# A change to a kernel

A Trainium2 kernel in raw Bass for eight cores. Each change is traced through the code before it is run; then its result is given, and at the end why.

## The inputs

From the reference program:

~~~python
kernel_name = 'mk_sandwich_d1_jaxref_1024_50769d'
def setup_inputs(seed: int = 0):
    np.random.seed(seed)
    _w = jnp.asarray
    def _L0_attn_setup():
        import jax, jax.numpy as jnp
        import numpy as np
        DIM = 1024
        HEADS = 16
        HEAD_DIM = DIM // HEADS
        SCALE = HEAD_DIM ** (-0.5)
        key = jax.random.key(seed)
        ks = jax.random.split(key, 6)
        B, N = (2, 2048)
        s = DIM ** (-0.5)
        return {'x': jax.random.normal(ks[0], (B, N, DIM), dtype=jnp.float32), 'Wq': jax.random.normal(ks[1], (DIM, DIM), dtype=jnp.float32) * s, 'Wk': jax.random.normal(ks[2], (DIM, DIM), dtype=jnp.float32) * s, 'Wv': jax.random.normal(ks[3], (DIM, DIM), dtype=jnp.float32) * s, 'Wo': jax.random.normal(ks[4], (DIM, DIM), dtype=jnp.float32) * s, 'bo': jnp.zeros((DIM,), dtype=jnp.float32)}
    _L0_attn_in = _L0_attn_setup()
    def _L0_ffn_setup():
        import jax, jax.numpy as jnp
        import numpy as np
        D_IN, D_HID = (1024, 4096)
        def _ternary(key, shape):
            return jax.random.randint(key, shape, -1, 2).astype(jnp.float32)
        def _tlin(x, w, s):
            return jnp.einsum('bsi,oi->bso', x, w) * s
        key = jax.random.key(seed)
        ks = jax.random.split(key, 12)
        inv = lambda fan: 1.0 / np.sqrt(fan).astype(np.float32)
        return {'x': jax.random.normal(ks[0], (4, 2048, D_IN), dtype=jnp.float32), 'w1_w': _ternary(ks[1], (D_HID, D_IN)), 'w1_s': jax.random.uniform(ks[2], (D_HID,), dtype=jnp.float32) * inv(D_IN), 'w2_w': _ternary(ks[3], (D_HID, D_IN)), 'w2_s': jax.random.uniform(ks[4], (D_HID,), dtype=jnp.float32) * inv(D_IN), 'h1_w': _ternary(ks[5], (D_HID, D_HID)), 'h1_s': jax.random.uniform(ks[6], (D_HID,), dtype=jnp.float32) * inv(D_HID), 'h2_w': _ternary(ks[7], (D_HID, D_HID)), 'h2_s': jax.random.uniform(ks[8], (D_HID,), dtype=jnp.float32) * inv(D_HID), 'w3_w': _ternary(ks[9], (D_IN, D_HID)), 'w3_s': jax.random.uniform(ks[10], (D_IN,), dtype=jnp.float32) * inv(D_HID)}
    _L0_ffn_in = _L0_ffn_setup()
    _d = {
        "L0_attn_x": _L0_attn_in["x"],
        "L0_attn_Wq": _L0_attn_in["Wq"],
        "L0_attn_Wk": _L0_attn_in["Wk"],
        "L0_attn_Wv": _L0_attn_in["Wv"],
        "L0_attn_Wo": _L0_attn_in["Wo"],
        "L0_attn_bo": _L0_attn_in["bo"],
        "L0_ffn_w1_w": _L0_ffn_in["w1_w"],
        "L0_ffn_w1_s": _L0_ffn_in["w1_s"],
        "L0_ffn_w2_w": _L0_ffn_in["w2_w"],
        "L0_ffn_w2_s": _L0_ffn_in["w2_s"],
        "L0_ffn_h1_w": _L0_ffn_in["h1_w"],
        "L0_ffn_h1_s": _L0_ffn_in["h1_s"],
        "L0_ffn_h2_w": _L0_ffn_in["h2_w"],
        "L0_ffn_h2_s": _L0_ffn_in["h2_s"],
        "L0_ffn_w3_w": _L0_ffn_in["w3_w"],
        "L0_ffn_w3_s": _L0_ffn_in["w3_s"],
    }
    _x0 = _d["L0_attn_x"]
    _d["L0_attn_x"] = jax.random.normal(jax.random.fold_in(jax.random.key(seed), 1), (8, 4096, 1024), dtype=_x0.dtype)
    del _x0
    return _d
~~~

## The kernel

This version passes the check below. Parts that the changes do not touch are left out, as marked.

~~~python
import numpy as np
import contextlib
import concourse.bass as bass
import concourse.mybir as mybir
from concourse.bass_utils import run_bass_kernel_spmd
F32 = mybir.dt.float32
BF16 = mybir.dt.bfloat16
AF = mybir.ActivationFunctionType
ALU = mybir.AluOpType
AX = mybir.AxisListType.X
D = 1024
DC = 8
HID = 4096
HC = 32
NP = 8
NG = 8
# ... lines 17 to 37 left out
    what, _ = step_kind(i)
# ... lines 39 to 44 left out
STEP_NO = {ki: n for n, ki in enumerate(STEPS)}
def w_index(i):
    what, n = step_kind(i)
# ... lines 48 to 68 left out
BACK_OF = {n if what == "conv" else w_index(STEPS[n][1]): m
           for m, (what, n) in enumerate(RING) if BACK[m]}
# ... lines 71 to 78 left out
def slots(k, i):
    if k < NG:
        return [k * 128 + s for s in range(slots_until(i - 1), slots_until(i))]
    if k == NG and i < 2:
        return [NG * 128 + i]
# ... lines 84 to 104 stand in the diff
    dram = lambda n, sh, dt=F32, kind="ExternalInput": nc.dram_tensor(n, sh, dt, kind=kind).ap()
    xS = dram("xS", [NG, 128, DC * 512])
    wvH = dram("wvH", [2, 128, DC * 512])
    wkq = dram("wkq", [NP, 128, 2 * DC * 128])
    woF = dram("woF", [DC, 128, D])
# ... lines 110 to 114 left out
    outT = dram("outT", [D, S], kind="ExternalOutput")
    wB = dram("wB", [WIDX, 128, 2048], BF16, kind="Internal")
    woB = dram("woB", [4, 128, 2048], BF16, kind="Internal")
    kD = dram("kD", [NP, 128, S], BF16, kind="Internal")
    qD = dram("qD", [NP, 128, S], BF16, kind="Internal")
    vD = dram("vD", [NP, 128, S], BF16, kind="Internal")
# ... lines 121 to 123 left out
    with ctx:
        sb = lambda n, sh, dt=F32: ctx.enter_context(nc.sbuf_tensor(n, sh, dt))
        sem = lambda n: ctx.enter_context(nc.semaphore(n))
        ones_b = sb("ones_b", [128, 128], BF16)
        ones_f = sb("ones_f", [128, 128], F32)
# ... lines 129 to 132 left out
        bo_sb = sb("bo_sb", [128, DC], F32)
        bo_c = sb("bo_c", [128, DC], F32)
        bsum = sb("bsum", [128, 2], F32)
        w1s_sb = sb("w1s_sb", [128, HC], F32)
        w2s_sb = sb("w2s_sb", [128, HC], F32)
# ... lines 138 to 140 left out
        w1h = sb("w1h", [128, HC], F32)
        w12h = sb("w12h", [128, HC], F32)
        negM = sb("negM", [128, NP * NG], F32)
# ... lines 144 to 150 left out
        kT = [sb(f"kT{i}", [128, S], BF16) for i in range(2)]
        vT = [sb(f"vT{i}", [128, S], BF16) for i in range(2)]
        qT = [sb(f"qT{i}", [128, 512], BF16) for i in range(2)]
# ... lines 154 to 158 left out
        att = [sb(f"att{i}", [128, 512], BF16) for i in range(NP)]
        lnb = sb("lnb", [128, 6 * 512], F32)
        LN = lambda i: lnb[:, 512 * i:512 * (i + 1)]
        psum = ctx.enter_context(nc.psum_tensor("psum", [128, 4096], F32))
        PB = lambda b: psum[:, 512 * b:512 * (b + 1)]
        actx = contextlib.ExitStack()
        sa = lambda n, sh, dt=F32: actx.enter_context(nc.sbuf_tensor(n, sh, dt))
        xn = sa("xn", [128, DC * S], BF16)
        XN = lambda c, a, b: xn[:, a // 512 * 4096 + c * 512 + a % 512:][:, 0:b - a]
        wvS = [sa(f"wvS{i}", [128, DC * 512], BF16) for i in range(2)]
# ... lines 169 to 176 stand in the diff
        hB = sf("hB", [128, HC * 512], BF16)
        gB = sf("gB", [128, HC * 512], BF16)
# ... lines 179 to 185 left out
        d_const = sem("d_const")
        d_x = [sem(f"d_x{i}") for i in range(NG)]
        d_wv = [sem(f"d_wv{i}") for i in range(2)]
        d_wkq = [sem(f"d_wkq{i}") for i in range(2)]
        d_wof = sem("d_wof"); d_wos = sem("d_wos")
# ... lines 191 to 197 stand in the diff
        d_wcb = [sem(f"d_wcb{i}") for i in range(NRING)]
        d_ml = sem("d_ml")
# ... lines 200 to 203 left out
        v_set = sem("v_set"); v_cst = sem("v_cst"); t_bo = sem("t_bo"); v_bo = sem("v_bo")
        s_sq = sem("s_sq"); t_st = sem("t_st"); v_m = sem("v_m"); v_t1 = sem("v_t1")
# ... lines 206 to 212 stand in the diff
        t_sc = sem("t_sc"); s_exp = sem("s_exp"); t_pv = sem("t_pv"); v_acc = sem("v_acc")
        v_f2 = sem("v_f2"); v_f3 = sem("v_f3"); t_rs = sem("t_rs")
# ... lines 215 to 225 left out
        def fw(k, i):
            return STEP_NO[(k, i)] + 1
# ... lines 228 to 235 stand in the diff
                if count["bd"]:
# ... lines 237 to 242 stand in the diff
                    t.wait_ge(v_var, s - 1)
                t.wait_ge(d_x[s], 16)
                for c in range(DC):
                    x = XN(c, s * 512, s * 512 + 512)
                    t.matmul(PB(b), ones_b[:, :], x, start=(c == 0), stop=(c == DC - 1))
                    t.wait_ge(s_sq, s * DC + c + 1)
                    o = (s * DC + c) % 12 * 512
                    t.matmul(PB(b + 1), ones_b[:, :], pT[:, o:o + 512],
                             start=(c == 0), stop=(c == DC - 1)).then_inc(t_st, 1)
            def v_step(n):
                z, h, ch = PROJ_NO[("v", n)], n // 16, n % 16 * 2
                t.wait_ge(d_wv[h], 16)
                if n < 16:
                    t.wait_ge(v_xn, DC * (ch // 4 + 1))
                for e in range(2):
                    if z > 0:
                        t.wait_ge(s_ev, 2 * z - 1 + e)
                    for c in range(DC):
                        m = t.matmul(PB(5 + e), XN(c, (ch + e) * 128, (ch + e) * 128 + 128),
# ... lines 262 to 264 left out
            def kq_step(n):
                z, p, s = PROJ_NO[("kq", n)], n // 8, n % 8
                t.wait_ge(d_wkq[p % 2], 16 * (p // 2 + 1))
                for e in range(2):
                    if z > 0:
                        t.wait_ge(s_ev, 2 * z - 1 + e)
                    for c in range(DC):
                        o = (e * DC + c) * 128
                        m = t.matmul(PB(5 + e), wkqS[p % 2][:, o:o + 128],
                                     XN(c, s * 512, s * 512 + 512),
# ... lines 275 to 286 stand in the diff
            def bound(p):
                t.wait_ge(v_dg, 4 * (p + 1))
                bank7_free()
                t.matmul(psum[:, 3584:3616], ones_f[:, :], dg[:, :], start=True, stop=True,
                         skip_group_check=True).then_inc(t_bd, 1)
                count["bd"] += 1
            def pv(g):
                n, c = g // 16, g % 16
# ... lines 295 to 300 stand in the diff
                    first, last = c == 0 and j == 0, c == 15 and j == 1
                    t.matmul(psum[0:64, 2048:2560], v[:, kc:kc + 64], pT[:, o:o + 512],
                             start=first, stop=last, skip_group_check=True, tile_position=(0, 0))
                    m = t.matmul(psum[64:128, 2048:2560], v[:, kc + 64:kc + 128],
                                 pT[:, o + 512:o + 1024],
                                 start=first, stop=last, skip_group_check=True, tile_position=(0, 64))
                m.then_inc(t_pv, 1)
            def attention(g):
                n, c = g // 16, g % 16
                if c == 1 and n > 0:
                    t.wait_ge(v_f3, n)
                    bank7_free()
                    for i, part in enumerate((accH, accL)):
                        t.matmul(psum[0:64, 3584:4096], ones_b[:, 0:64], part[:, 0:512],
                                 start=(i == 0), stop=(i == 1), skip_group_check=True,
                                 tile_position=(0, 0))
                        m = t.matmul(psum[64:128, 3584:4096], ones_b[:, 0:64], part[:, 512:1024],
                                     start=(i == 0), stop=(i == 1), skip_group_check=True,
                                     tile_position=(0, 64))
# ... lines 320 to 327 stand in the diff
                        kc = (2 * c + j) * 128
                        t.matmul(PB(2 * j), kT[n % 2][0:64, kc:kc + 128], qT[n % 2][0:64, :],
                                 start=True, stop=True, skip_group_check=True, tile_position=(0, 0))
                        t.matmul(PB(2 * j + 1), kT[n % 2][64:128, kc:kc + 128], qT[n % 2][64:128, :],
                                 start=True, stop=True, skip_group_check=True,
# ... lines 333 to 335 left out
                elif c == 2:
                    pv(g - 2)
# ... lines 338 to 370 stand in the diff
                    else:
                        kq_step(n)
                for n in NORM.get(a, []):
# ... lines 374 to 379 stand in the diff
                wr = ring[m % NRING]
                W = lambda c: wr[:, c * 128:(c + 1) * 128]
                t.wait_ge((d_wc if CAST[m] else d_wr)[m % NRING], 16 * loads(m))
                g = k - 1
                if what == "w3":
# ... lines 385 to 390 left out
                    if half == 0:
                        if j == 2 or j >= 5 or (k == NG + 1 and j > 2):
                            t.wait_ge(s_o, 8 * gg + j - 1)
                        elif j in (3, 4):
                            t.wait_ge(v_pj, 8 * g + 4 + j)
                    for c in range(16):
                        mm = t.matmul(PB(5 + j % 2), W(c), H(16 * half + c),
                                      start=(half == 0 and c == 0), stop=(half == 1 and c == 15),
                                      skip_group_check=True)
                    mm.then_inc(t_fw, 1)
                elif what == "wo":
                    for e in range(2):
# ... lines 403 to 405 left out
                        if j < 2:
                            if k == 1:
                                t.wait_ge(s_ev, 2 * len(PROJ))
# ... lines 409 to 412 left out
                        for c in range(DC):
                            mm = t.matmul(PB(6 - j % 2), W(e * DC + c), att[c][:],
                                          start=(c == 0), stop=(c == DC - 1), skip_group_check=True)
                        mm.then_inc(t_wo if e == 0 else t_fw, 1)
                elif what == "w12":
# ... lines 418 to 423 left out
                    for c in range(DC):
                        if n == 0:
                            t.wait_ge(v_l2, 8 * g + c + 1)
                        mm = t.matmul(PB(5), W(c), ln2b[c][:], start=(c == 0), stop=(c == DC - 1),
                                      skip_group_check=True)
# ... lines 429 to 435 left out
                else:
# ... lines 437 to 450 left out
                    for c in range(16):
                        mm = t.matmul(PB(5 + j % 2), W(c), src(16 * half + c),
                                      start=(half == 0 and c == 0), stop=(half == 1 and c == 15),
                                      skip_group_check=True)
# ... lines 455 to 462 left out
            def result_sums(gg):
# ... lines 464 to 466 left out
                else:
                    t.wait_ge(v_v2, NG)
                    t.wait_ge(s_fl, NP * NG)
# ... lines 470 to 503 left out
        def scalar(s):
# ... lines 505 to 510 left out
            def squares(i):
                s.wait_ge(d_x[i], 16)
                for c in range(DC):
# ... lines 514 to 517 left out
                    s.activation(out=pT[:, o:o + 512], in_=XN(c, i * 512, i * 512 + 512),
                                 func=AF.Square).then_inc(s_sq, 1)
# ... lines 520 to 525 left out
            def v_step(n):
                z = PROJ_NO[("v", n)]
                if n >= 2:
                    s.wait_ge(d_vst[n % 2], 16 * (n // 2))
                dst = vt[n % 2].rearrange("p (r c o) -> p r c o", c=2, o=128)
                for e in range(2):
                    s.wait_ge(t_ev, 2 * z + 1 + e)
                    s.activation(out=dst[:, :, e, :],
                                 in_=PB(5 + e).rearrange("p (r o) -> p r o", o=128),
                                 func=AF.Copy).then_inc(s_ev, 1)
# ... lines 536 to 547 stand in the diff
                s.activation(out=bnd2[:], in_=bnd2[:], func=AF.Ln, bias=epsT[:, 0:1]).then_inc(s_bl, 1)
                s.wait_ge(s_bl, p + 1)
                s.activation(out=bnd2[:], in_=bnd2[:], func=AF.Exp, scale=0.5).then_inc(s_bx, 1)
            def attention(g):
                n, c = g // 16, g % 16
                if c == 1 and n > 0:
# ... lines 554 to 557 left out
                    s.activation(out=recT[:], in_=PB(7), func=AF.Ln).then_inc(s_fl, 1)
                    s.wait_ge(s_fl, n)
                    s.activation(out=recT[:], in_=recT[:], func=AF.Exp, scale=-1.0).then_inc(s_rec, 1)
                if n < NP * NG:
                    if now[0] == GELU:
                        use(EXPLN)
                    if c == 0 and n < NP:
                        s.wait_ge(v_neg, n + 1)
                    col = (n % 8) * NG + n // 8
                    for j in range(2):
# ... lines 568 to 572 left out
                        s.activation(out=pT[:, o:o + 1024], in_=psum[:, j * 1024:(j + 1) * 1024],
# ... lines 574 to 580 left out
            for i in range(8):
                if i + 2 < 8:
                    squares(i + 2)
                if i + 1 < 8:
                    rstd(i + 1)
# ... lines 586 to 597 stand in the diff
                    else:
                        kq_step(n)
                if a in BOUND:
                    bound(BOUND[a])
            def step(k, i):
                what, n = step_kind(i)
                g = k - 1
                if what == "w3" and n % 2 == 1:
                    j = n // 2
                    s.wait_ge(t_fw, fw(k, i))
                    s.activation(out=G1(j), in_=PB(5 + j % 2), func=AF.Copy,
                                 scale=w3s_sb[:, j:j + 1])
                    s.activation(out=G1(8 + j), in_=PB(5 + j % 2), func=AF.Square,
                                 scale=w3s_sb[:, j:j + 1]).then_inc(s_o, 1)
                elif what == "wo":
                    for e in range(2):
                        j = 2 * n + e
                        s.wait_ge(v_pj, 8 * g + j + 1)
                        s.activation(out=G1(24 + j), in_=G1(16 + j), func=AF.Square).then_inc(s_psq, 1)
                elif what == "w12":
# ... lines 618 to 623 left out
                    s.activation(out=TM(4 + n % 2), in_=PB(5), func=AF.Tanh,
                                 scale=w1h[:, n:n + 1]).then_inc(s_th, 1)
# ... lines 626 to 642 left out
            for k in range(1, NG + 2):
                g = k - 1
                for i in range(NSTEP if k <= NG else 20):
                    if has_step(k, i):
                        step(k, i)
                    if k <= NG:
                        if i == 10:
# ... lines 650 to 653 left out
                            s.activation(out=LN(2), in_=PB(7), func=AF.Ln, scale=1.0 / D,
# ... lines 655 to 670 left out
                    if k <= NG:
                        if 11 <= i <= 14:
                            for j in (2 * (i - 11), 2 * (i - 11) + 1):
                                s.wait_ge(v_x2, 8 * g + j + 1)
                                s.activation(out=G1(24 + j), in_=TM(j),
                                             func=AF.Square).then_inc(s_xsq, 1)
                        gelus(k, i)
            result_rstd(NG - 1)
        def vector(v):
            v.memset(ones_b[:], 1.0).then_inc(v_set, 1)
            v.memset(ones_f[:], 1.0).then_inc(v_set, 1)
# ... lines 682 to 686 left out
            v.memset(selB[64:128, :], 1.0).then_inc(v_set, 1)
            for i in range(4):
# ... lines 689 to 706 stand in the diff
                if s >= 2:
                    v.wait_ge(d_m[s % 2], 16 * (s // 2))
                    v.wait_ge(v_u, DC * (s - 1))
                v.tensor_scalar(out=m, in0=PB(b), scalar1=1.0 / D, scalar2=None,
                                op0=ALU.mult).then_inc(v_m, 1)
                v.wait_ge(v_m, s + 1)
                v.tensor_tensor(out=rr, in0=m, in1=m, op=ALU.mult).then_inc(v_t1, 1)
                v.wait_ge(v_t1, s + 1)
                v.scalar_tensor_tensor(out=rr, in0=PB(b + 1), scalar=1.0 / D, in1=rr,
                                       op0=ALU.mult, op1=ALU.subtract).then_inc(v_var, 1)
            def normalise(s):
                m, rr = LN(s % 2), LN(2 + s % 2)
                v.wait_ge(s_rr, s + 1)
                if s > 0:
                    v.wait_ge(v_xn, DC * s)
                v.tensor_tensor(out=LN(4), in0=m, in1=rr, op=ALU.mult).then_inc(v_mr, 1)
                for c in range(DC):
# ... lines 724 to 726 left out
                    if n >= 2:
                        v.wait_ge(v_xn, n - 1)
                    v.tensor_tensor(out=u, in0=x, in1=rr, op=ALU.mult).then_inc(v_u, 1)
                    if c % 2 == 1:
                        for e in range(2):
                            x = XN(c - 1 + e, s * 512, s * 512 + 512)
                            u = LN(5) if e == 0 else recT[:]
                            if c == 1 and e == 0:
                                v.wait_ge(v_mr, s + 1)
# ... lines 736 to 757 stand in the diff
                    v.tensor_scalar(out=dg[:, 8 * i:8 * i + 8], in0=nrm[:, p % 2 * 8:p % 2 * 8 + 8],
                                    scalar1=quad[:, i:i + 1], scalar2=None,
                                    op0=ALU.mult).then_inc(v_dg, 1)
            def bound_2(p):
                v.wait_ge(t_bd, p + 1)
                if p > 0:
                    v.wait_ge(v_neg, p)
                v.tensor_reduce(out=kmax[:, 0:2],
                                in_=psum[:, 3584:3600].rearrange("p (h k) -> p h k", k=8),
                                axis=AX, op=ALU.max).then_inc(v_km, 1)
                v.wait_ge(v_km, p + 1)
                v.tensor_scalar(out=bnd[:], in0=psum[:, 3600:3608], scalar1=kmax[:, 0:1],
                                scalar2=None, op0=ALU.mult).then_inc(v_pa, 1)
                v.wait_ge(v_pa, p + 1)
                v.scalar_tensor_tensor(out=bnd2[:], in0=psum[:, 3608:3616], scalar=kmax[:, 1:2],
                                       in1=bnd[:], op0=ALU.mult, op1=ALU.max).then_inc(v_bd, 1)
            def bound_3(p):
                v.wait_ge(s_bx, p + 1)
                v.tensor_scalar(out=negM[:, p * NG:(p + 1) * NG], in0=bnd2[:], scalar1=-0.125,
                                scalar2=SHIFT, op0=ALU.mult, op1=ALU.add).then_inc(v_neg, 1)
            def wo_centre(c):
                w = lnb[:, 1024:2048]
                v.wait_ge(d_wof, 16 * (c + 1))
                if c > 0:
                    v.wait_ge(v_woc, c)
                v.tensor_reduce(out=wom[:, 0:1], in_=w, axis=AX, op=ALU.add).then_inc(v_wor, 1)
                v.wait_ge(v_wor, c + 1)
                v.tensor_scalar(out=wom[:, 1:2], in0=wom[:, 0:1], scalar1=1.0 / D, scalar2=None,
                                op0=ALU.mult).then_inc(v_wom, 1)
# ... lines 787 to 794 stand in the diff
            def add(g, j):
# ... lines 796 to 798 left out
                if c == 0:
                    if n > 0:
                        v.wait_ge(v_f3, n)
                    v.tensor_tensor(out=acc[:], in0=pT[:, o - 1024:o], in1=pT[:, o:o + 1024],
                                    op=ALU.add).then_inc(v_acc, 1)
                else:
                    v.wait_ge(v_acc, acc_no(g, j) - 1)
                    v.tensor_tensor(out=acc[:], in0=acc[:], in1=pT[:, o:o + 1024],
                                    op=ALU.add).then_inc(v_acc, 1)
            def second_half():
                if later[0] is not None:
                    g, later[0] = later[0], None
                    add(g, 1)
            def attention(g):
                n, c = g // 16, g % 16
                second_half()
                if c == 1 and n > 0:
                    v.wait_ge(s_rec, n)
                    if n > NP:
# ... lines 818 to 820 left out
                    v.tensor_tensor(out=att[(n - 1) % 8][:], in0=PB(4), in1=recT[:],
                                    op=ALU.mult).then_inc(v_att, 1)
                if n < NP * NG:
                    if c > 0:
                        add(g, 0)
                    later[0] = g
                if n < NP * NG and c == 15:
# ... lines 828 to 833 left out
                    v.tensor_tensor(out=accL[:], in0=acc[:], in1=accH[:],
                                    op=ALU.subtract).then_inc(v_f3, 1)
            variance(0)
            for s in range(8):
# ... lines 838 to 864 stand in the diff
                for n in NORM.get(a, []):
                    norm_max(n)
                if a + 1 in BOUND:
                    bound_1(BOUND[a + 1])
                if a in BOUND:
# ... lines 870 to 877 stand in the diff
                if what == "wo":
                    for e in range(2):
# ... lines 880 to 884 left out
                        v.tensor_scalar(out=G1(16 + j), in0=PB(6 - j % 2), scalar1=bo_c[:, j:j + 1],
                                        scalar2=None, op0=ALU.add).then_inc(v_pj, 1)
                elif what == "w12":
# ... lines 888 to 893 left out
                    v.scalar_tensor_tensor(out=TM(6 + n % 2), in0=TM(4 + n % 2), scalar=1.0,
                                           in1=PB(5), op0=ALU.add, op1=ALU.mult).then_inc(v_a, 1)
# ... lines 896 to 898 left out
                    v.scalar_tensor_tensor(out=H(n), in0=PB(6), scalar=w12h[:, n:n + 1],
                                           in1=TM(6 + n % 2), op0=ALU.mult,
                                           op1=ALU.mult).then_inc(v_h, 1)
                elif what in ("h1", "h2") and n % 2 == 1:
# ... lines 903 to 909 left out
                    v.tensor_scalar(out=TM(o % 4), in0=PB(5 + j % 2), scalar1=sc[:, j:j + 1],
                                    scalar2=None, op0=ALU.mult).then_inc(v_st, 1)
            def result_mean(gg):
                v.wait_ge(t_os1, gg + 1)
                v.wait_ge(v_l2, 8 * min(gg + 2, NG))
                v.tensor_scalar(out=LN(0), in0=PB(7), scalar1=1.0 / D, scalar2=None,
                                op0=ALU.mult).then_inc(v_m3, 1)
                v.wait_ge(v_m3, gg + 1)
                v.tensor_tensor(out=LN(1), in0=LN(0), in1=LN(0), op=ALU.mult).then_inc(v_t3, 1)
            def result_variance(gg):
                v.wait_ge(t_os2, gg + 1)
                v.wait_ge(v_t3, gg + 1)
                v.scalar_tensor_tensor(out=LN(2), in0=PB(7), scalar=1.0 / D, in1=LN(1),
                                       op0=ALU.mult, op1=ALU.subtract).then_inc(v_v3, 1)
            def result_mean_rstd(gg):
                v.wait_ge(s_rro, gg + 1)
                v.tensor_tensor(out=LN(3), in0=LN(0), in1=LN(2), op=ALU.mult).then_inc(v_mr3, 1)
            def result(gg, j):
# ... lines 928 to 931 left out
                v.tensor_tensor(out=u, in0=G1(j), in1=LN(2), op=ALU.mult).then_inc(v_r1, 1)
# ... lines 933 to 935 left out
                v.tensor_tensor(out=u, in0=u, in1=LN(3), op=ALU.subtract).then_inc(v_r2, 1)
                v.wait_ge(v_r2, n + 1)
                v.wait_ge(d_x2l[j % 2], 16 * (n // 2 + 1))
                v.tensor_tensor(out=x2l[j % 2][:], in0=u, in1=x2l[j % 2][:],
                                op=ALU.add).then_inc(v_res, 1)
            for k in range(1, NG + 2):
                g = k - 1
                for i in range(NSTEP if k <= NG else 20):
                    if has_step(k, i):
                        step(k, i)
                    if k <= NG:
                        if i == 10:
# ... lines 948 to 950 left out
                            v.tensor_tensor(out=LN(1), in0=LN(0), in1=LN(0),
                                            op=ALU.mult).then_inc(v_m2, 1)
                        if 11 <= i <= 14:
# ... lines 954 to 957 left out
                            for j in (2 * (i - 11), 2 * (i - 11) + 1):
                                if j >= 2:
                                    v.wait_ge(v_x2, 8 * g + j - 1)
                                v.tensor_tensor(out=LN(4 + j % 2), in0=G1(16 + j), in1=LN(2),
                                                op=ALU.mult).then_inc(v_u1, 1)
                            for j in (2 * (i - 11), 2 * (i - 11) + 1):
                                v.wait_ge(v_u1, 8 * g + j + 1)
                                v.wait_ge(d_xl[j // 4], 16 * (g + 1))
                                v.tensor_tensor(out=TM(j), in0=LN(4 + j % 2), in1=TM(j),
                                                op=ALU.add).then_inc(v_x2, 1)
                        if i == 16:
# ... lines 969 to 971 left out
                            v.scalar_tensor_tensor(out=LN(2), in0=PB(7), scalar=1.0 / D, in1=LN(1),
                                                   op0=ALU.mult, op1=ALU.subtract).then_inc(v_v2, 1)
# ... lines 974 to 976 left out
                            v.tensor_tensor(out=LN(3), in0=LN(0), in1=LN(2),
                                            op=ALU.mult).then_inc(v_mr2, 1)
                        if 16 <= i <= 19:
                            for j in (2 * (i - 16), 2 * (i - 16) + 1):
                                if j >= 2:
                                    v.wait_ge(v_l2, 8 * g + j - 1)
                                v.tensor_tensor(out=LN(4 + j % 2), in0=TM(j), in1=LN(2),
                                                op=ALU.mult).then_inc(v_u2, 1)
                            if i == 16:
                                v.wait_ge(v_mr2, g + 1)
                            for j in (2 * (i - 16), 2 * (i - 16) + 1):
                                v.wait_ge(v_u2, 8 * g + j + 1)
                                v.tensor_tensor(out=ln2b[j][:], in0=LN(4 + j % 2), in1=LN(3),
                                                op=ALU.subtract).then_inc(v_l2, 1)
# ... lines 991 to 1018 left out
        def gpsimd(e):
            def x_in(s):
                e.dma_start(out=xn[:, s * 4096:(s + 1) * 4096], in_=xS[s]).then_inc(d_x[s], 16)
            def wv_in(h):
                e.dma_start(out=wvS[h][:], in_=wvH[h]).then_inc(d_wv[h], 16)
            def wkq_in(p):
                if p >= 2:
# ... lines 1026 to 1037 stand in the diff
                e.dma_start(out=ring[m % NRING][:], in_=wF[RING[m][1]]).then_inc(d_wc[m % NRING], 16)
# ... lines 1039 to 1045 stand in the diff
                    convert_out(m - 2)
                if m < NPRE:
# ... lines 1048 to 1055 stand in the diff
                    m = NPRE + n
                    ring_free(e, m)
# ... lines 1058 to 1065 left out
            def result_out(gg, j):
                e.wait_ge(v_res, 8 * gg + j + 1)
                e.dma_start(out=outT[j * 128:(j + 1) * 128, gg * 512:(gg + 1) * 512],
                            in_=x2l[j % 2][:]).then_inc(d_os[j % 2], 16)
                if j + 2 < DC:
# ... lines 1071 to 1077 stand in the diff
                g = k - 1
                for i in range(NSTEP if k <= NG else 20):
# ... lines 1080 to 1110 left out
        def sync(y):
            for (dst, src) in [(bo_sb, bo_r), (w1s_sb, w1s), (w2s_sb, w2s), (h1s_sb, h1s),
                               (h2s_sb, h2s), (w3s_sb, w3s)]:
                y.dma_start(out=dst[:], in_=src).then_inc(d_const, 16)
            def v_store(n):
                h, ch = n // 16, n % 16 * 2
                y.wait_ge(s_ev, 2 * PROJ_NO[("v", n)] + 2)
                y.dma_start(out=vD[4 * h:4 * h + 4, :, ch * 128:ch * 128 + 256]
                            .rearrange("r p t -> p r t"),
                            in_=vt[n % 2].rearrange("p (r t) -> p r t", t=256)
                            ).then_inc(d_vst[n % 2], 16)
# ... lines 1122 to 1143 stand in the diff
                y.dma_start(out=lnb[:, 1024:2048], in_=woF[c]).then_inc(d_wof, 16)
            def wo_out(c):
                y.wait_ge(v_woc, c + 1)
                for st in range(4):
                    y.dma_start(out=woB[st].rearrange("p (e c o) -> p e c o", c=DC, o=128)[:, :, c, :],
                                in_=woc[:, st * 256:(st + 1) * 256].rearrange("p (e o) -> p e o", o=128)
                                ).then_inc(d_wos, 16)
            for s in range(8):
                y.wait_ge(v_m, s + 1)
                y.dma_start(out=mD[s], in_=LN(s % 2)).then_inc(d_m[s % 2], 16)
# ... lines 1154 to 1160 stand in the diff
            for a in range(16 * NP):
                for what, n in AFTER.get(a, []):
                    if what == "v":
                        v_store(n)
                    else:
# ... lines 1166 to 1176 stand in the diff
                    return
                m = NPRE + n
# ... lines 1179 to 1198 left out
            for k in range(1, NG + 2):
                for i in range(NSTEP if k <= NG else 20):
# ... lines 1201 to 1206 left out
                    for a in slots(k, i):
                        if a % 16 == 10 and a // 16 + 1 < NP * NG:
# ... lines 1209 to 1216 left out
def kernel(L0_attn_x, L0_attn_Wq, L0_attn_Wk, L0_attn_Wv, L0_attn_Wo, L0_attn_bo,
# ... lines 1218 to 1221 left out
    B, S, _ = x.shape
# ... lines 1223 to 1235 left out
        blocks(f(L0_ffn_h2_w), 2048)], axis=0)
# ... lines 1237 to 1258 left out
~~~

## The check

Each version is built for the chip and then run in the instruction-level simulator with its race detector on. The run must end, and the outputs must be finite and agree with the reference within bounds. A version can fail by a data race, a semaphore race, a deadlock, NaN or inf, wrong values, a read of memory that it has not written, or a refusal by the build. The simulator fills memory that was never written with NaN and refuses most reads of bytes that still belong to an earlier tile.

## Change 1, to the kernel above

~~~diff
--- before.py
+++ after.py
@@ -84,21 +84,21 @@
     return []
 PROJ = []
 for s in range(8):
-    PROJ += [("v", 2 * s), ("v", 2 * s + 1), ("kq", s), ("kq", 8 + s)]
-LATER = []
-for p in range(2, NP):
-    LATER += [("kq", 8 * p + s) for s in range(8)]
-    if p < 4:
-        LATER += [("v", 16 + 8 * (p - 2) + n) for n in range(8)]
-PROJ += LATER
+    PROJ += [("v", 2 * s), ("v", 2 * s + 1), ("kq", s)]
+AFTER = {}
+for n in range(8):
+    AFTER.setdefault(n * 10 // 8, []).append(("kq", 8 + n))
+MIDDLE = [("kq", 16 + s) for s in range(8)] + [("v", 16 + n) for n in range(4)] + \
+         [("kq", 24 + s) for s in range(8)] + [("v", 20 + n) for n in range(12)] + \
+         [("kq", 32 + s) for s in range(8)]
+for n, x in enumerate(MIDDLE):
+    AFTER.setdefault(10 + n * 48 // 40, []).append(x)
+for n in range(24):
+    AFTER.setdefault(58 + 2 * n, []).append(("kq", 40 + n))
+PROJ += [x for a in sorted(AFTER) for x in AFTER[a]]
 PROJ_NO = {x: n for n, x in enumerate(PROJ)}
-AFTER = {}
-for n, x in enumerate(LATER):
-    AFTER.setdefault(n * 57 // 40 if n < 40 else 57 + 2 * (n - 40), []).append(x)
-KQ = [n for what, n in PROJ if what == "kq"]
-KQ_NO = {n: o for o, n in enumerate(KQ)}
-NORM = {a + 1: [n for what, n in x if what == "kq"] for a, x in AFTER.items()}
-BOUND = {a + 3: n // 8 for a, x in AFTER.items() for what, n in x if what == "kq" and n % 8 == 7}
+NORM = {a + 2: [n for what, n in x if what == "kq"] for a, x in AFTER.items()}
+BOUND = {a + 4: n // 8 for a, x in AFTER.items() for what, n in x if what == "kq" and n % 8 == 7}
 def build(S=4096):
     assert S == 512 * NG
     nc = bass.Bass("TRN2", target_bir_lowering=False)
@@ -169,8 +169,9 @@
         wkqS = [sa(f"wkqS{i}", [128, 2 * DC * 128], BF16) for i in range(2)]
         kqt = [sa(f"kqt{i}", [128, 512], BF16) for i in range(4)]
         vt = [sa(f"vt{i}", [128, 1024], BF16) for i in range(2)]
-        nsq = [sa(f"nsq{i}", [128, 512], BF16) for i in range(4)]
-        woc = vt[0]
+        nsqk = [sa(f"nsqk{i}", [128, 512], BF16) for i in range(3)]
+        nsqq = [sa(f"nsqq{i}", [128, 512], BF16) for i in range(3)]
+        woc = sa("woc", [128, 1024], BF16)
         actx.close()
         bctx = contextlib.ExitStack()
         sf = lambda n, sh, dt=F32: bctx.enter_context(nc.sbuf_tensor(n, sh, dt))
@@ -191,7 +192,8 @@
         d_kqs = [sem(f"d_kqs{i}") for i in range(4)]
         d_vst = [sem(f"d_vst{i}") for i in range(2)]
         d_m = [sem(f"d_m{i}") for i in range(2)]
-        d_kv = [sem(f"d_kv{i}") for i in range(2)]
+        d_kq = [sem(f"d_kq{i}") for i in range(2)]
+        d_v = [sem(f"d_v{i}") for i in range(2)]
         d_wr = [sem(f"d_wr{i}") for i in range(NRING)]
         d_wc = [sem(f"d_wc{i}") for i in range(NRING)]
         d_wb = [sem(f"d_wb{i}") for i in range(NRING)]
@@ -206,7 +208,7 @@
         v_var = sem("v_var"); s_ln = sem("s_ln"); s_rr = sem("s_rr"); v_mr = sem("v_mr")
         v_u = sem("v_u"); v_xn = sem("v_xn")
         t_ev = sem("t_ev"); s_ev = sem("s_ev")
-        v_nsq = sem("v_nsq"); t_nm = sem("t_nm"); v_nr = sem("v_nr"); v_dg = sem("v_dg")
+        v_nsq = sem("v_nsq"); s_nsq = sem("s_nsq"); t_nm = sem("t_nm"); v_nr = sem("v_nr"); v_dg = sem("v_dg")
         t_bd = sem("t_bd"); v_km = sem("v_km"); v_pa = sem("v_pa"); v_bd = sem("v_bd")
         s_bl = sem("s_bl"); s_bx = sem("s_bx"); v_neg = sem("v_neg")
         v_wor = sem("v_wor"); v_wom = sem("v_wom"); v_woc = sem("v_woc")
@@ -228,8 +230,14 @@
         def acc_no(g, j):
             n, c = g // 16, g % 16
             return 31 * n + (1 if c == 0 else 2 * c + j)
+        def kq_tile(n, e):
+            if n < 8 and e == 0:
+                return kT[0][:, n * 512:(n + 1) * 512]
+            if n == 0:
+                return qT[0][:]
+            return kqt[(2 * n + e) % 4][:]
         def tensor(t):
-            count = {"nm": 0, "bd": 0, "rs": 0}
+            count = {"nm": 0, "bd": 0, "rs": 0, "bo": 0}
             def bank7_free():
                 if count["nm"]:
                     t.wait_ge(v_nr, count["nm"])
@@ -237,6 +245,8 @@
                     t.wait_ge(v_bd, count["bd"])
                 if count["rs"]:
                     t.wait_ge(s_fl, count["rs"])
+                if count["bo"]:
+                    t.wait_ge(v_bo, 1)
             def stats(s):
                 b = 2 * (s % 2)
                 if s >= 2:
@@ -275,12 +285,12 @@
                                      start=(c == 0), stop=(c == DC - 1))
                     m.then_inc(t_ev, 1)
             def norms(n):
-                o = KQ_NO[n]
-                t.wait_ge(v_nsq, 2 * o + 2)
+                t.wait_ge(v_nsq, n + 1)
+                t.wait_ge(s_nsq, n + 1)
                 bank7_free()
                 for i, (sl, e) in enumerate([(selA, 0), (selB, 0), (selA, 1), (selB, 1)]):
                     m = t.matmul(psum[32 * i:32 * i + 32, 3584:4096], sl[:, :],
-                                 nsq[(2 * o + e) % 4][:], start=True, stop=True,
+                                 (nsqq if e else nsqk)[n % 3][:], start=True, stop=True,
                                  skip_group_check=True, tile_position=(0, 32 * i))
                 m.then_inc(t_nm, 1)
                 count["nm"] += 1
@@ -295,6 +305,8 @@
                 if c == 0 and n > 0:
                     t.wait_ge(v_att, n)
                 v = vT[n % 2]
+                if c == 0:
+                    t.wait_ge(d_v[n % 2], 16 * (n // 2 + 1))
                 for j in range(2):
                     t.wait_ge(s_exp, 2 * g + 1 + j)
                     o, kc = (g % 3) * 2048 + j * 1024, (2 * c + j) * 128
@@ -320,8 +332,10 @@
                     m.then_inc(t_rs, 1)
                     count["rs"] += 1
                 if n < NP * NG:
-                    if c == 0:
-                        t.wait_ge(d_kv[n % 2], 48 * (n // 2 + 1))
+                    if g == 0:
+                        t.wait_ge(s_ev, 2 * PROJ_NO[("kq", 7)] + 2)
+                    elif c == 0:
+                        t.wait_ge(d_kq[n % 2], 32 * ((n + 1) // 2))
                     for j in range(2):
                         if g > 0:
                             t.wait_ge(s_exp, 2 * g - 1 + j)
@@ -338,33 +352,29 @@
                     pv(g - 1)
                 elif c > 2:
                     pv(g - 1)
+            def bias_sum():
+                t.wait_ge(v_cst, 3)
+                bank7_free()
+                t.matmul(psum[:, 3584:3585], ones_f[:, :], bsum[:, 0:1], start=True, stop=True,
+                         skip_group_check=True).then_inc(t_bo, 1)
+                count["bo"] = 1
             t.wait_ge(v_set, 8)
-            t.wait_ge(v_cst, 3)
-            t.matmul(psum[:, 3584:3585], ones_f[:, :], bsum[:, 0:1], start=True,
-                     stop=True).then_inc(t_bo, 1)
             stats(0)
             stats(1)
             for s in range(8):
                 if s + 2 < 8:
                     stats(s + 2)
-                if s == 0:
-                    t.wait_ge(v_bo, 2)
                 if s >= 2:
                     norms(s - 2)
-                    norms(8 + s - 2)
                 v_step(2 * s)
                 v_step(2 * s + 1)
                 kq_step(s)
-                kq_step(8 + s)
-            for s in (6, 7):
-                norms(s)
-                norms(8 + s)
+            norms(6)
+            norms(7)
             bound(0)
             t.wait_ge(v_var, 8)
             for a in range(16 * NP):
                 attention(a)
-                if a == 0:
-                    bound(1)
                 for what, n in AFTER.get(a, []):
                     if what == "v":
                         v_step(n)
@@ -374,6 +384,8 @@
                     norms(n)
                 if a in BOUND:
                     bound(BOUND[a])
+                if a == 4:
+                    bias_sum()
             def step(k, i):
                 what, n = step_kind(i)
                 m = NPRE + STEP_NO[(k, i)]
@@ -536,12 +548,17 @@
             def kq_step(n):
                 z = PROJ_NO[("kq", n)]
                 for e in range(2):
-                    m = 2 * KQ_NO[n] + e
+                    m = 2 * n + e
                     if m >= 4:
                         s.wait_ge(d_kqs[m % 4], 16 * (m // 4))
-                        s.wait_ge(v_nsq, m - 3)
+                    if e == 0 and n >= 10:
+                        s.wait_ge(v_nsq, n - 1)
                     s.wait_ge(t_ev, 2 * z + 1 + e)
-                    s.activation(out=kqt[m % 4][:], in_=PB(5 + e), func=AF.Copy).then_inc(s_ev, 1)
+                    if e == 1:
+                        if n >= 3:
+                            s.wait_ge(t_nm, n - 2)
+                        s.activation(out=nsqq[n % 3][:], in_=PB(6), func=AF.Square).then_inc(s_nsq, 1)
+                    s.activation(out=kq_tile(n, e), in_=PB(5 + e), func=AF.Copy).then_inc(s_ev, 1)
             def bound(p):
                 use(EXPLN)
                 s.wait_ge(v_bd, p + 1)
@@ -586,12 +603,9 @@
                 v_step(2 * i)
                 v_step(2 * i + 1)
                 kq_step(i)
-                kq_step(8 + i)
             bound(0)
             for a in range(16 * NP):
                 attention(a)
-                if a == 0:
-                    bound(1)
                 for what, n in AFTER.get(a, []):
                     if what == "v":
                         v_step(n)
@@ -689,18 +703,20 @@
                 m = v.memset(quad[32 * i:32 * i + 1, i:i + 1], 1.0)
             v.memset(epsT[:], EPS).then_inc(v_set, 1)
             v.wait_ge(v_set, 8)
-            v.wait_ge(d_const, 16 * 6)
-            v.tensor_scalar(out=w1h[:], in0=w1s_sb[:], scalar1=0.5, scalar2=None,
-                            op0=ALU.mult).then_inc(v_cst, 1)
-            v.wait_ge(v_cst, 1)
-            v.tensor_tensor(out=w12h[:], in0=w1h[:], in1=w2s_sb[:], op=ALU.mult).then_inc(v_cst, 1)
-            v.tensor_reduce(out=bsum[:, 0:1], in_=bo_sb[:], axis=AX, op=ALU.add).then_inc(v_cst, 1)
-            v.wait_ge(t_bo, 1)
-            v.tensor_scalar(out=bsum[:, 1:2], in0=psum[:, 3584:3585], scalar1=1.0 / D, scalar2=None,
-                            op0=ALU.mult).then_inc(v_bo, 1)
-            v.wait_ge(v_bo, 1)
-            v.tensor_scalar(out=bo_c[:], in0=bo_sb[:], scalar1=bsum[:, 1:2], scalar2=None,
-                            op0=ALU.subtract).then_inc(v_bo, 1)
+            def constants():
+                v.wait_ge(d_const, 16 * 6)
+                v.tensor_scalar(out=w1h[:], in0=w1s_sb[:], scalar1=0.5, scalar2=None,
+                                op0=ALU.mult).then_inc(v_cst, 1)
+                v.wait_ge(v_cst, 1)
+                v.tensor_tensor(out=w12h[:], in0=w1h[:], in1=w2s_sb[:], op=ALU.mult).then_inc(v_cst, 1)
+                v.tensor_reduce(out=bsum[:, 0:1], in_=bo_sb[:], axis=AX, op=ALU.add).then_inc(v_cst, 1)
+            def bias_centre():
+                v.wait_ge(t_bo, 1)
+                v.tensor_scalar(out=bsum[:, 1:2], in0=psum[:, 3584:3585], scalar1=1.0 / D,
+                                scalar2=None, op0=ALU.mult).then_inc(v_bo, 1)
+                v.wait_ge(v_bo, 1)
+                v.tensor_scalar(out=bo_c[:], in0=bo_sb[:], scalar1=bsum[:, 1:2], scalar2=None,
+                                op0=ALU.subtract).then_inc(v_bo, 1)
             def variance(s):
                 b, m, rr = 2 * (s % 2), LN(s % 2), LN(2 + s % 2)
                 v.wait_ge(t_st, DC * (s + 1))
@@ -736,22 +752,19 @@
                             v.wait_ge(v_u, n + e)
                             v.tensor_tensor(out=x, in0=u, in1=LN(4), op=ALU.subtract).then_inc(v_xn, 1)
             def norm_squares(n):
-                z = PROJ_NO[("kq", n)]
-                for e in range(2):
-                    m = 2 * KQ_NO[n] + e
-                    v.wait_ge(s_ev, 2 * z + 1 + e)
-                    if m >= 4:
-                        v.wait_ge(t_nm, (m - 4) // 2 + 1)
-                    v.tensor_tensor(out=nsq[m % 4][:], in0=kqt[m % 4][:], in1=kqt[m % 4][:],
-                                    op=ALU.mult).then_inc(v_nsq, 1)
+                v.wait_ge(s_ev, 2 * PROJ_NO[("kq", n)] + 1)
+                if n >= 3:
+                    v.wait_ge(t_nm, n - 2)
+                v.tensor_tensor(out=nsqk[n % 3][:], in0=kq_tile(n, 0), in1=kq_tile(n, 0),
+                                op=ALU.mult).then_inc(v_nsq, 1)
             def norm_max(n):
-                v.wait_ge(t_nm, KQ_NO[n] + 1)
+                v.wait_ge(t_nm, n + 1)
                 if n >= 16 and n % 8 == 0:
                     v.wait_ge(v_dg, 4 * (n // 8 - 1))
                 v.tensor_reduce(out=nrm[:, n % 16:n % 16 + 1], in_=PB(7), axis=AX,
                                 op=ALU.max).then_inc(v_nr, 1)
             def bound_1(p):
-                v.wait_ge(v_nr, 16 if p < 2 else 8 * (p + 1))
+                v.wait_ge(v_nr, 8 * (p + 1))
                 if p > 0:
                     v.wait_ge(t_bd, p)
                 for i in range(4):
@@ -787,8 +800,6 @@
                 v.wait_ge(v_wom, c + 1)
                 if c > 0:
                     v.wait_ge(d_wos, 16 * 4 * c)
-                else:
-                    v.wait_ge(d_vst[0], 16 * 16)
                 v.tensor_scalar(out=woc[:], in0=w, scalar1=wom[:, 1:2], scalar2=None,
                                 op0=ALU.subtract).then_inc(v_woc, 1)
             later = [None]
@@ -838,27 +849,22 @@
                 if s + 1 < 8:
                     variance(s + 1)
                 normalise(s)
-                for n in (s, 8 + s):
-                    if s >= 2:
-                        norm_max(n - 2)
-                    if s >= 1:
-                        norm_squares(n - 1)
+                if s >= 2:
+                    norm_max(s - 2)
+                if s >= 1:
+                    norm_squares(s - 1)
             norm_max(6)
             norm_squares(7)
-            norm_max(14)
-            norm_squares(15)
             norm_max(7)
-            norm_max(15)
             bound_1(0)
             bound_2(0)
             bound_3(0)
-            bound_1(1)
             for a in range(16 * NP):
                 attention(a)
-                if a == 0:
-                    bound_2(1)
-                if a == 1:
-                    bound_3(1)
+                if a == 2:
+                    constants()
+                if a == 5:
+                    bias_centre()
                 for what, n in AFTER.get(a, []):
                     if what == "kq":
                         norm_squares(n)
@@ -870,8 +876,8 @@
                     bound_2(BOUND[a])
                 if a - 1 in BOUND:
                     bound_3(BOUND[a - 1])
-                if 48 <= a < 112 and a % 8 == 6:
-                    wo_centre((a - 48) // 8)
+                if a % 6 == 5 and a < 48:
+                    wo_centre(a // 6)
             def step(k, i):
                 what, n = step_kind(i)
                 g = k - 1
@@ -1026,12 +1032,11 @@
                     e.wait_ge(t_ev, 2 * PROJ_NO[("kq", 8 * (p - 2) + 7)] + 2)
                 e.dma_start(out=wkqS[p % 2][:], in_=wkq[p]).then_inc(d_wkq[p % 2], 16)
             x_in(0)
+            wkq_in(0)
             wv_in(0)
-            x_in(1)
-            wkq_in(0)
+            for s in range(1, 8):
+                x_in(s)
             wkq_in(1)
-            for s in range(2, 8):
-                x_in(s)
             wv_in(1)
             def convert(m):
                 ring_free(e, m)
@@ -1039,7 +1044,7 @@
             def convert_out(m):
                 e.wait_ge(d_wc[m % NRING], 16 * loads(m))
                 e.dma_start(out=wB[RING[m][1]], in_=ring[m % NRING][:]).then_inc(d_wcb[m % NRING], 16)
-            e.wait_ge(d_x[7], 16)
+            e.wait_ge(d_v[0], 16)
             wkq_in(2)
             for m in range(NPRE + 2):
                 if m >= 2:
@@ -1048,8 +1053,8 @@
                     if m >= 8:
                         e.wait_ge(s_exp, 7 * (m - 8) + 1)
                     convert(m)
-                if m in (1, 11, 18, 24, 29):
-                    wkq_in(3 + (1, 11, 18, 24, 29).index(m))
+                if m in (11, 14, 18, 25, 29):
+                    wkq_in(3 + (11, 14, 18, 25, 29).index(m))
             def weights_in(n):
                 k, i = STEPS[n]
                 if is_cast(k, i):
@@ -1071,7 +1076,8 @@
                     x2_in(gg, j + 2)
             for r in range(4):
                 e.wait_ge(d_kqs[r], 16 * 32)
-            e.wait_ge(v_nsq, 128)
+            e.wait_ge(v_nsq, 64)
+            e.wait_ge(t_nm, 64)
             for r in range(2):
                 e.wait_ge(d_vst[r], 16 * 16)
             for k in range(1, NG + 2):
@@ -1122,22 +1128,23 @@
             def kq_store(n):
                 p, s = n // 8, n % 8
                 for e, dst in enumerate((kD, qD)):
-                    m = 2 * KQ_NO[n] + e
                     y.wait_ge(s_ev, 2 * PROJ_NO[("kq", n)] + 1 + e)
                     y.dma_start(out=dst[p, :, s * 512:(s + 1) * 512],
-                                in_=kqt[m % 4][:]).then_inc(d_kqs[m % 4], 16)
+                                in_=kq_tile(n, e)).then_inc(d_kqs[(2 * n + e) % 4], 16)
             def kvq_in(n):
                 k, p = n // 8, n % 8
                 if n >= 2:
                     y.wait_ge(t_pv, 16 * (n - 1))
                 if k == 0:
                     for r in range(4):
-                        y.wait_ge(d_kqs[r], 16 * 4 * max(p + 1, 2))
+                        y.wait_ge(d_kqs[r], 16 * 4 * (p + 1))
                     for r in range(2):
                         y.wait_ge(d_vst[r], 16 * (8 if p < 4 else 16))
-                y.dma_start(out=kT[n % 2][:], in_=kD[p]).then_inc(d_kv[n % 2], 16)
-                y.dma_start(out=qT[n % 2][:], in_=qD[p, :, k * 512:(k + 1) * 512]).then_inc(d_kv[n % 2], 16)
-                y.dma_start(out=vT[n % 2][:], in_=vD[p]).then_inc(d_kv[n % 2], 16)
+                if n > 0:
+                    y.dma_start(out=kT[n % 2][:], in_=kD[p]).then_inc(d_kq[n % 2], 16)
+                    y.dma_start(out=qT[n % 2][:],
+                                in_=qD[p, :, k * 512:(k + 1) * 512]).then_inc(d_kq[n % 2], 16)
+                y.dma_start(out=vT[n % 2][:], in_=vD[p]).then_inc(d_v[n % 2], 16)
             def wo_in(c):
                 if c > 0:
                     y.wait_ge(v_woc, c)
@@ -1154,7 +1161,6 @@
                 v_store(2 * s)
                 v_store(2 * s + 1)
                 kq_store(s)
-                kq_store(8 + s)
             kvq_in(0)
             for r in range(2):
                 y.wait_ge(d_m[r], 16 * 4)
@@ -1166,11 +1172,14 @@
                         kq_store(n)
                 if a % 16 == 10:
                     kvq_in(a // 16 + 1)
-                if 48 <= a < 112 and a % 8 == 0:
-                    if a > 48:
-                        wo_out((a - 48) // 8 - 1)
-                    wo_in((a - 48) // 8)
-            wo_out(DC - 1)
+                if a % 6 == 2 and a < 50:
+                    if a == 2:
+                        y.wait_ge(v_xn, 8 * DC)
+                    else:
+                        wo_out(a // 6 - 1)
+                    wo_in(a // 6)
+                elif a == 50:
+                    wo_out(DC - 1)
             def weights_in(n):
                 k, i = STEPS[n]
                 if is_cast(k, i):
~~~

### Trace

1. Hunks in order.
 - Schedule: `PROJ` keeps kq 0..7 in the prologue. `AFTER` holds kq 8..63 and v 16..31. `NORM` moves to a+2, `BOUND` to a+4.
 - SBUF: `nsq` becomes `nsqk[3]` and `nsqq[3]`; `woc` gets its own 2 KiB.
 - Semaphores: `d_kv` becomes `d_kq` and `d_v`; `s_nsq` is new.
 - `kq_tile`: k of n<8 goes straight into `kT[0]`, q of n=0 into `qT[0]`.
 - TensorE: new waits in `norms`, `pv`, `attention`; `bias_sum` moves to a=4 in bank 7.
 - ScalarE: Square from bank 6 into `nsqq`.
 - VectorE: `constants` at a=2, `bias_centre` at a=5, `wo_centre` at a=5,11,..,47.
 - Pool and SP: load order, `d_v[0]` gate, `wkq_in` points, `wo_in` from a=2.

2. Schedule numbers. kq 8..15 fall at a=0,1,2,3,5,6,7,8. The 40 `MIDDLE` entries fall at 10..56, and kq 40..63 at 58..104. The kq order is 0..63, so plain n replaces `KQ_NO`. The list holds 24+8+40+24=96 entries, matching 64 kq and 32 v. `BOUND` holds 12, 22, 36, 60, 76, 92, 108 for pairs 1..7. ScalarE needs `v_neg` for these pairs at a=16, 32, ..., 112; each `bound_3` runs one trip after `BOUND`, so each is in time.

3. Can `kqt` be overwritten early? Tile m waits `d_kqs[m % 4]` at 16*(m//4), so the store of m-4 has landed. The e=0 slots (0 and 2) are also read by `norm_squares`; n>=10 waits `v_nsq >= n-1`, covering n-2. For n=8 and 9 the earlier k tiles were in `kT[0]`, so slots 0 and 2 were unused. Slots 1 and 3 have only the DMA reader. One store per semaphore is in flight at a time, because even the `kT[0]` tiles take the `d_kqs` wait.

4. `nsqq` and `nsqk`: both writers wait `t_nm >= n-2`, meaning norms 0..n-3 are done, which frees slot n%3. `norms(n)` waits both `v_nsq` and `s_nsq` at n+1. For a cycle, ScalarE at kq n would have to wait on a norm that TensorE places later. Prologue n=7 needs norms(4), issued at s=6. n=10 at a=2 needs norms(7), before the loop. n=11 at a=3 needs norms(8) at a=2; n=15 at a=8 needs norms(12) at a=7. In the middle, three kq steps span at least three trips, so a+2 comes first.

5. Bank 6 now has two ScalarE reads, with only the later Copy raising `s_ev`. Could TensorE overwrite it during Square? The Trainium skill's PSUM page describes ScalarE's queue as strict FIFO. The same reliance shows in the w3 step, where Copy carries no increment and Square raises `s_o`. Since Copy follows Square and bank 6 is reused only at `s_ev` 2z, the reuse is ordered.

6. Direct k and q. At g=0 TensorE waits `s_ev >= 2*23+2 = 48`, after all eight `kT[0]` parts and `qT[0]`. n=1 waits `d_kq[1] >= 32`, n=2 `d_kq[0] >= 32`, n=4 `d_kq[0] >= 64`. As n=0 issues no kT or qT load, (n+1)//2 counts correctly. `vT[0]` waits `d_v[0] >= 16`.

7. `kvq_in(2)` at a=26 overwrites `kT[0]`. Its readers are scores (`t_pv >= 16`), the stores (`d_kqs >= 192`) and `norm_squares` 0..7. The last follow from `norms`, which waits `v_nsq`, ahead of the PV steps counted by `t_pv`. All three sets are ordered.

8. SP waits. Pair 1 at a=10 needs the store of kq 15, issued at a=8. Pair 4 at a=58 needs kq 39 (a=56) and v 31 (a=47). Pair 7 at a=106 needs kq 63 (a=104). None asks for a later store on its own queue.

9. Pool. `d_v[0]` needs only prologue stores. `wkq_in(3)` follows m=11, whose conversion needs `s_exp` 22, near g=10; kq 24 uses it at a=24. m=14 needs 43 (g=21) for use at a=48; m=18 needs 71 (g=35) for 58; m=25 needs 120 (g=59) for 74; m=29 needs 148 (g=73) for 90. The t_ev waits name kq 15, 23, 31, 39, 47 at a=8, 18, 32, 56, 72. All precede the uses.

10. Bias in bank 7. `constants` at a=2 raises `v_cst` to 3; TensorE reads `bsum` at a=4 after that wait and `bank7_free`. That needs `v_nr` 11, from norm_max(10), VectorE's work at a=4. norms(11) at a=5 then waits `v_bo >= 1`, which VectorE raises before reaching norm_max(11). No cycle, and the bank is guarded.

11. The removed `v_bo >= 2` wait covered `bo_c`. Is its much later VectorE read still ordered? The DRAIN page warns that adjacent VectorE instructions can read stale data without a semaphore. Here many VectorE instructions intervene. `norm_squares(12)`, behind the `bo_c` write in strict FIFO order, raises `v_nsq`, TensorE waits on it for `norms(12)`, and VectorE then waits `t_nm`. That chain orders it. `w1h` and `w12h` lie behind `v_cst >= 3`, waited by TensorE.

12. `wo`: c=0..7 load at a=2,8,..,44, centre at 5,..,47, store at 8,..,50. The first overwrite of LN(2) and LN(3) waits `v_xn >= 64`, the end of normalisation, so rr is finished. `woc` reuse waits `d_wos` 64c, and reload waits `v_woc`. The old `d_vst` wait belonged to the `vt[0]` alias and is no longer needed.

13. Phase end: Pool waits `v_nsq` 64 and `t_nm` 64, covering the writers and readers of the new square buffers, besides the `d_kqs` and `d_vst` totals. The final `d_wos` consumer is in omitted lines. Added phase-one space is 2 KiB for squares and 2 KiB for `woc`; the total, including the ring, cannot be formed. The activation-table choice for Square is unchanged in kind: prologue `squares` already uses it.

14. Forecast: no fault is found. The riskiest new access is the overwrite of `kT[0]` by `kvq_in(2)`, closed by `y.wait_ge(t_pv, 16 * (n - 1))` and the `d_kqs` waits. Remaining doubt lies in SBUF room and unseen phase-change lines. The version is expected to pass.

Verdict before the run: it passes the check (chance of passing: 80 in 100).

### Result

The version passed the check. It also gave the right result on a Trainium2 chip.

## Why change 1 passed

A near version deadlocked:

~~~text
DeadlockException: Deadlock detected!
simulate(): machine quiescent with 5 timeline(s) still parked — deadlock:
  Core 0: PE waits for DVE, DVE waits for PE.
  Core 0: PE is stuck at I-975 (EventSemaphore, just before kernel.py:293): v_bo (Sem162) is 0 and must be >= 1. DVE I-54223 (TensorScalarPtr, kernel.py:716) would add 1, but comes 3 instructions after I-54220, where DVE is stuck; 1 more instruction would add to it.
  Core 0: DVE is stuck at I-54220 (EventSemaphore, just before kernel.py:765): t_nm (Sem177) is 11 and must be >= 12. PE I-979 (Matmult, kernel.py:293) would add 1, but comes 4 instructions after I-975, where PE is stuck; 52 more instructions would add to it.
[cut]
~~~

From that version to this one:

~~~diff
--- before.py
+++ after.py
@@ -98,5 +98,4 @@
 PROJ += [x for a in sorted(AFTER) for x in AFTER[a]]
 PROJ_NO = {x: n for n, x in enumerate(PROJ)}
-KQ_NO = {n: n for n in range(64)}
 NORM = {a + 2: [n for what, n in x if what == "kq"] for a, x in AFTER.items()}
 BOUND = {a + 4: n // 8 for a, x in AFTER.items() for what, n in x if what == "kq" and n % 8 == 7}
@@ -865,4 +864,6 @@
                 if a == 2:
                     constants()
+                if a == 5:
+                    bias_centre()
                 for what, n in AFTER.get(a, []):
                     if what == "kq":
@@ -876,6 +877,4 @@
                 if a - 1 in BOUND:
                     bound_3(BOUND[a - 1])
-                if a == 5:
-                    bias_centre()
                 if a % 6 == 5 and a < 48:
                     wo_centre(a // 6)
~~~

The easiest place to break was bank 7 at trip a == 5. On TensorE, `bias_sum()` runs at a == 4, after `norms(10)`, and sets `count["bo"] = 1`. From then on every `bank7_free()` includes `t.wait_ge(v_bo, 1)`, first for `norms(11)` at a == 5. VectorE's `norm_max(11)`, in the same trip, waits `t_nm` for 12.

So `bias_centre()` must come before `norm_max(11)` in VectorE's program order. In this version it does: the lines `if a == 5:` / `bias_centre()` stand ahead of the `AFTER` and `NORM` loops. Its own wait, `t_bo`, is met by `bias_sum()`, which needs `v_cst` 3, from `constants()` at a == 2, `v_bd` 1, from `bound_2(0)` before the loop, and `v_nr` 11, from `norm_max(10)` at a == 4.

The near version had the call after the `NORM` loop and the bound calls. Its message fits: PE I-975 waits for `v_bo`, at 0, and DVE I-54220 waits for `t_nm`, at 11 and needing 12. DVE I-54223, which would raise `v_bo`, stands 3 instructions behind I-54220, and PE I-979, which would raise `t_nm`, stands 4 behind I-975. The deciding rule comes from the code and the message: an engine stopped at a wait cannot reach an increment placed later in its own stream.

The trace in hindsight. The forecast was right. Step 10 decided it: `norms(11)` waits for `v_bo`, "which VectorE raises before reaching norm_max(11)", and that order, apart from the removed unused line `KQ_NO`, is the difference from the deadlocked version.

Recounted: `BOUND` trips 12, 22, 36, 60, 76, 92, 108; `s_ev` 48; `d_kq` 32, 32, 64; Pool thresholds 22, 43, 71, 120, 148.

Step 5 infers from strict FIFO that Square's read of bank 6 is over when Copy raises `s_ev`. Step 13 leaves the final `d_wos` consumer and the SBUF total to left-out lines. The pass settles that the kernel fits and that the check meets no race there; the right result on the chip is one observation, not proof of every ordering.

To carry over. When a shared PSUM bank's guard gains a wait on another engine, find the first use of the bank behind that guard, and check that the other engine issues the releasing instruction before its own wait on that use, down to the order of calls inside one loop trip.
